# A change to a kernel

A Trainium2 kernel in raw Bass. Each change is traced through the code before it is run; then its result is given, and at the end why.

## The inputs

The reference program's inputs, by name, type and shape:

~~~text
x: float32 [4, 256, 256]
ctx_2048: float32 [4, 64, 256]
mask_BxS2_ik0: int32 [4, 64]
mask_Bx1xSxS2_ff0: float32 [4, 1, 256, 64]
mask_BxS2_bf1: bool [4, 64]
L0_xattn_q_w: float32 [256, 256]
L0_xattn_q_b: float32 [256]
L0_xattn_kv_w: float32 [256, 512]
L0_xattn_kv_b: float32 [512]
L0_xattn_out_w: float32 [256, 256]
L0_xattn_out_b: float32 [256]
L0_xattn_postnorm_w: float32 [256]
L0_xattn_mlp_w1: float32 [256, 1024]
L0_xattn_mlp_b1: float32 [1024]
L0_xattn_mlp_w2: float32 [1024, 256]
L0_xattn_mlp_b2: float32 [256]
L1_xattn_Wq: float32 [256, 256]
L1_xattn_bq: float32 [256]
L1_xattn_Wk: float32 [256, 64]
L1_xattn_bk: float32 [64]
L1_xattn_Wv: float32 [256, 64]
L1_xattn_bv: float32 [64]
L1_xattn_Wo: float32 [256, 256]
L1_xattn_bo: float32 [256]
L1_xattn_gamma: float32 [256]
L1_xattn_beta: float32 [256]
L2_xattn_ln1_scale: float32 [256]
L2_xattn_ln1_offset: float32 [256]
L2_xattn_wq1: float32 [256, 2048]
L2_xattn_bq1: float32 [2048]
L2_xattn_wk1: float32 [256, 2048]
L2_xattn_bk1: float32 [2048]
L2_xattn_wv1: float32 [256, 2048]
L2_xattn_bv1: float32 [2048]
L2_xattn_wo1: float32 [2048, 256]
L2_xattn_bo1: float32 [256]
L2_xattn_bias_k1: float32 [1, 1, 16, 128]
L2_xattn_bias_v1: float32 [1, 1, 16, 128]
L2_xattn_ln2_scale: float32 [256]
L2_xattn_ln2_offset: float32 [256]
L2_xattn_wq2: float32 [256, 2048]
L2_xattn_bq2: float32 [2048]
L2_xattn_wk2: float32 [256, 2048]
L2_xattn_bk2: float32 [2048]
L2_xattn_wv2: float32 [256, 2048]
L2_xattn_bv2: float32 [2048]
L2_xattn_wo2: float32 [2048, 256]
L2_xattn_bo2: float32 [256]
L2_xattn_bias_k2: float32 [1, 1, 16, 128]
L2_xattn_bias_v2: float32 [1, 1, 16, 128]
L2_xattn_ln_mlp_scale: float32 [256]
L2_xattn_ln_mlp_offset: float32 [256]
L2_xattn_w_fc1: float32 [256, 1024]
L2_xattn_b_fc1: float32 [1024]
L2_xattn_w_fc2: float32 [1024, 256]
L2_xattn_b_fc2: float32 [256]
L3_xattn_ln1_w: float32 [256]
L3_xattn_ln1_b: float32 [256]
L3_xattn_q_w: float32 [256, 256]
L3_xattn_q_b: float32 [256]
L3_xattn_k_w: float32 [256, 256]
L3_xattn_k_b: float32 [256]
L3_xattn_v_w: float32 [256, 256]
L3_xattn_v_b: float32 [256]
L3_xattn_cproj_w: float32 [256, 256]
L3_xattn_cproj_b: float32 [256]
L3_xattn_ln2_w: float32 [256]
L3_xattn_ln2_b: float32 [256]
L3_xattn_fc_w: float32 [256, 1024]
L3_xattn_fc_b: float32 [1024]
L3_xattn_proj_w: float32 [1024, 256]
L3_xattn_proj_b: float32 [256]
~~~

## The kernel

This version passes the check below. Parts that the changes do not touch are left out, as marked.

~~~python
from contextlib import ExitStack
import concourse.bass as bass
from concourse import mybir
P = 128
B, S, D, T = 4, 256, 256, 64
NQ = B * S // P
NC = D // P
F = 4 * D
NF = F // P
H0 = 16
H2, DH2 = 16, 128
NK2 = B * T + 1
KEYS0 = S + T
GROUP = 4
DIRECT = 4
TURN_AT = ((10, 14), (4, 6))
STACKS0 = 3
ROWS0 = 49
NEG0 = -1.0e30
NEG3 = -3.4028234663852886e38
SCORES, TURNS = (0, 1), (2,)
ATTENDED, SIDE = (0,), (1,)
ALU = mybir.AluOpType
ACT = mybir.ActivationFunctionType
AX = mybir.AxisListType.X
# ... lines 26 to 29 left out
COLUMNS = [
# ... lines 31 to 40 left out
ROWS = ["L0_out_b", "L0_mlp_b2", "L1_bo", "L1_gamma", "L1_beta", "L2_bo1", "L2_bo2", "L2_b_fc2",
        "L3_cproj_b", "L3_proj_b"]
def column_table():
    at, n = {}, 0
    for name, k in COLUMNS:
        if n // P != (n + k - 1) // P:
            n = -(-n // P) * P
        at[name] = (n, k)
        n += k
    return at
class Ring:
    def __init__(self, filled, drained):
        self.filled, self.drained = filled, drained
        self.uses = [0] * len(filled)
        self.owed = [0] * len(filled)
        self.order = list(range(len(filled)))
        self.tiles = {}
    def take(self, key, drains=1, among=(0, 1, 2)):
        s = next(x for x in self.order if x in among)
        before = self.owed[s]
        self.order.remove(s)
        self.order.append(s)
        self.uses[s] += 1
        self.owed[s] += drains
        self.tiles[key] = (s, self.uses[s], self.owed[s])
        return s, before
    def slot(self, key):
        return self.tiles[key][0]
    def full(self, key):
        s, n, _ = self.tiles[key]
        return self.filled[s], n
    def empty(self, key):
        s, _, n = self.tiles[key]
        return self.drained[s], n
def build(nc, t, out):
    ctx = ExitStack()
    with ctx:
        def sb(name, shape, dt=F32):
            return ctx.enter_context(nc.sbuf_tensor(name, shape, dt))
        def sem(name):
            return ctx.enter_context(nc.semaphore(name))
        parts_dram = nc.dram_tensor("parts_dram", (2 * B, 4, P, KEYS0), F32, kind="Internal").ap()
        maskrow_dram = nc.dram_tensor("maskrow_dram", (B, 2, KEYS0), F32, kind="Internal").ap()
        wide_ps = ctx.enter_context(nc.psum_tensor("wide_ps", [P, 3, 1024], F32))
        narrow_ps = ctx.enter_context(nc.psum_tensor("narrow_ps", [P, 2, 512], F32))
        wide = Ring([sem(f"wide{i}_filled") for i in range(3)], [sem(f"wide{i}_drained") for i in range(3)])
        narrow = Ring([sem(f"narrow{i}_filled") for i in range(2)], [sem(f"narrow{i}_drained") for i in range(2)])
# ... lines 88 to 106 left out
        mx = sb("mx", [P, 3, 16])
# ... lines 108 to 111 left out
        HEAD_ROWS = [(1, GROUP), (32, GROUP)]
# ... lines 113 to 115 left out
        HEAD = 528
        headbuf = sb("headbuf", [P, 2 * HEAD])
        kT2 = headbuf[:, 0:NC * B * T].rearrange("p (c n) -> p c n", c=NC)
        with ExitStack() as twins:
            def twin(name, shape):
                return twins.enter_context(nc.sbuf_tensor(name, shape, F32R))
# ... lines 122 to 129 left out
        qT = xq[:, 0:2048].rearrange("p (c n) -> p c n", c=NC)
        actT = sb("actT", [P, NC, B * S])
        wstream = sb("wstream", [P, 8192])
        scoresb = sb("scoresb", [P, 3, 16 * 65])
        probs = sb("probs", [P, 2, 1024])
        scoresflat = scoresb[:].rearrange("p a n -> p (a n)")
        heads = [headbuf[:, 0:HEAD], headbuf[:, HEAD:2 * HEAD],
                 scoresflat[:, 1024:1024 + HEAD], scoresflat[:, 1024 + HEAD:1024 + 2 * HEAD]]
        mask0i = wsmall[0:B, 1344:1344 + T].bitcast(I32)
        mask3i = wsmall[:, 1280:1280 + B * T // 4].bitcast(U8)
        xparts = [xq_r[:, 0:2048].rearrange("p (c n) -> p c n", c=NC), actT_r]
        with ExitStack() as first:
            def sb0(name, shape, dt=F32R):
                return first.enter_context(nc.sbuf_tensor(name, shape, dt))
            parts0 = sb0("parts0", [P, 2, 2, 2, KEYS0])
            stack0 = sb0("stack0", [P, STACKS0, 2, 4, KEYS0])
            maskrow0 = sb0("maskrow0", [B, 2, KEYS0])
            vpad_mem = sb0("vpad0", [P, 3072], F32)
            vpad0 = [vpad_mem[:, 0:1024], vpad_mem[:, 2048:3072]]
            vctx0 = [vpad_mem[:, 1024 + 256 * b:1280 + 256 * b] for b in range(B)]
            turned_mem = sb0("turned0", [P, 3 * 5 * P], F32)
        region = sb("region", [P, 16416])
        w0 = wstream
        q_w0 = w0[:, 0:512].rearrange("p (c n) -> p c n", c=NC)
        kv_w0 = w0[:, 512:1536].rearrange("p (c two n) -> p c two n", c=NC, two=2)
        out_w0 = w0[:, 1536:2048].rearrange("p (c n) -> p c n", c=NC)
        MLP_LOW = [(2048, 4096), (0, 2048), (0, 2048)]
        MLP_HIGH = [(6144, 0), (4096, 6144), (4096, 6144)]
        def mlp_load(n, which):
            return wstream[:, MLP_LOW[n][which]:MLP_LOW[n][which] + 2048].rearrange("p (c n) -> p c n", c=(NC, NF)[which])
        def mlp_parts(n, which):
            return [wstream_r[:, at[n][which]:at[n][which] + 2048].rearrange("p (c n) -> p c n", c=(NC, NF)[which])
                    for at in (MLP_HIGH, MLP_LOW)]
        def mlp_high(copy, n, chunk):
            which, o = chunk // 2, chunk % 2 * 1024
            high, low = MLP_HIGH[n][which] + o, MLP_LOW[n][which] + o
            return copy(wstream_r[:, high:high + 1024], wstream[:, low:low + 1024])
        def mlp_low(engine, n, chunk):
            which, o = chunk // 2, chunk % 2 * 1024
            high, low = MLP_HIGH[n][which] + o, MLP_LOW[n][which] + o
            return engine.tensor_tensor(wstream_r[:, low:low + 1024], wstream[:, low:low + 1024],
                                        wstream_r[:, high:high + 1024].bitcast(F32), ALU.subtract)
        q_w1 = wsmall[:, 0:512].rearrange("p (c n) -> p c n", c=NC)
        k_w1 = wsmall[:, 512:640].rearrange("p (c n) -> p c n", c=NC)
# ... lines 174 to 177 left out
        G = region[:, 0:NC * H2 * NK2].rearrange("p (c h k) -> p c h k", c=NC, h=H2)
        VW = region[:, 8224:8224 + 8192].rearrange("p (b r n) -> p b r n", b=B, r=8)
        cB = xq[:, 0:H2 * NK2].rearrange("p (h k) -> p h k", h=H2)
        wring = [wstream[:, i * 4096:(i + 1) * 4096].rearrange("p (m n) -> p m n", m=4) for i in range(2)]
        cparts = scoresb_r[:].rearrange("p a n -> p (a n)")[:, 0:1024].rearrange("p (part c n) -> p part c n", part=2, c=NC)
        def kv_weights(a, h):
            g, o = 4 * a + h // GROUP, h % GROUP * P
            at = [w[:, g % 2 * 4096 + 1024:g % 2 * 4096 + 3072].rearrange("p (m c n) -> p m c n", m=2, c=NC)[:, :, :, o:o + P]
                  for w in (wstream, wstream_r)]
            high = probs_r[:, h % 2, 0:512].rearrange("p (m c n) -> p m c n", m=2, c=NC)
            return at[0], high, at[1]
        w3 = [wsmall[:, i * 512:(i + 1) * 512].rearrange("p (c n) -> p c n", c=NC) for i in range(4)]
        kbd3 = region[:, 8192:12288].rearrange("p (c b h k) -> p c b h k", c=NC, b=B, h=8)
        vpad3 = region[:, 12288:13312].rearrange("p (b r n) -> p b r n", b=B, r=8)
        load = {k: sem("loaded_" + k) for k in
                ("x", "xT0", "xT1", "ctxT", "ctxD", "cols", "rows", "mask0", "masks", "q_w0", "k_w0", "v_w0", "out_w0", "mlp0", "w1", "w3", "mlp2", "mlp3")}
        ring_loaded = [sem("ring0_loaded"), sem("ring1_loaded")]
        consts = sem("consts_ready")
        link_dve = sem("dve_step")
        link_pool = sem("pool_step")
        maskrow_ready = sem("maskrow_ready")
        maskrow_written = sem("maskrow_written")
        parts_written = sem("parts_written")
        stack_loaded = sem("stack_loaded")
        stat_ready = sem("stat_ready")
        rstd_ready = sem("rstd_ready")
        xn_ready = sem("xn_ready")
        x2_ready = sem("x2_ready")
        x_split = sem("mlp_input_split")
        w_high = sem("mlp_weights_high")
        w_split = sem("mlp_weights_split")
        hidden_split = sem("hidden_split")
        row_added = sem("row_added")
        vzero = sem("vpad_zeroed")
        kbd_ready = sem("kbd_ready")
        wk_ready = sem("wk_replicated")
        max_ready = sem("max_ready")
        shifted = sem("scores_shifted")
        exp_done = sem("exp_done")
        rcp_ready = sem("rcp_ready")
        prob_ready = sem("probs_normalized")
        bias_key = sem("bias_key_copied")
        hot_ready = sem("bias_values_spread")
        ctx_split = sem("context_split")
        kv_high = sem("kv_weights_high")
        kv_split = sem("kv_weights_split")
        stored = sem("out_stored")
        colrow = column_table()
        def column(name, i=0):
            r = colrow[name][0] + i
            return col[:, r // P, r % P:r % P + 1]
        def row(name):
            i = ROWS.index(name)
            return rows[:, i, :]
# ... lines 232 to 251 left out
        def side0(step):
            if step in EARLY0:
                return ("ln", EARLY0.index(step)), 0
            if step >= 64:
                return (TAIL0[step], B - 1) if step in TAIL0 else (None, None)
            if step < 0 or step % 16 not in SIDE0:
                return None, None
            b, job = step // 16, SIDE0[step % 16]
            if job[0] == "proj":
                return (job, b - 1) if b else (None, None)
            return (job, b + 1) if b + 1 < B else (None, None)
        def piece0(step):
            job, b = side0(step)
            return int(side0(step - 1) == (job, b))
        def side0_done(step):
            job, b = side0(step)
            return (job, b) if job and side0(step + 1) != (job, b) else (None, None)
        def projected0(step):
            if step < 0:
                return None
            job, b = side0(step)
            return 2 * b + job[1] if job and job[0] == "proj" else None
        def late0(step, lag):
            near = step - 1 - lag[1]
            return projected0(near) if near >= 64 else projected0(step - 1 - lag[0]) if step - 1 - lag[0] < 64 else None
# ... lines 277 to 279 left out
        def scores_of(u):
            return scoresb[:].rearrange("p a n -> p (a n)")[:, u % RING0 * 2 * KEYS0:(u % RING0 + 1) * 2 * KEYS0]
        def pair_of(tile, u, o=0):
            o += u % RING0 * 8
            return tile[:].rearrange("p a n -> p (a n)")[:, o:o + 2]
        TURNED0 = 6
        def turned_probs(u):
            if u >= len(units0):
                return probsT[:, u % 2, :]
            i = u % TURNED0
            flat = probsT[:].rearrange("p a n -> p (a n)")
            return flat[:, i * 640:(i + 1) * 640] if i < 3 else turned_mem[:, (i - 3) * 640:(i - 2) * 640]
        def done1(step):
            return units1[step - 3][0] if 0 <= step - 3 < len(units1) and units1[step - 3][1] == 1 else None
        def done2(step):
            return step - 2 if 0 <= step - 2 < NQ else None
        def done3(step):
            return step - 3 if 0 <= step - 3 < NQ else None
        qoff = lambda q: slice(q * P, (q + 1) * P)
        def diagonal(tile, offset, dims, width=None):
            a = tile[:, offset:offset + 1] if len(tile.shape) == 2 else tile[:].rearrange("p a b -> p (a b)")[:, offset:offset + 1]
            return bass.AP(tensor=a.tensor, offset=a.offset, ap=[list(a.ap[0])] + [list(d) for d in dims])
        def colrange(name):
            r, k = colrow[name]
            return col[:, r // P, r % P:r % P + k]
        block = ctx.enter_context(nc.Block())
        @block.tensor
        def _(pe):
            mm = nc.tensor.matmul
            def take_wide(key, drains=1, among=(0, 1, 2)):
                s, before = wide.take(key, drains, among)
                if before:
                    pe.wait_ge(wide.drained[s], before)
                return wide_ps[:, s, :], wide.filled[s]
            def take_narrow(key, drains=1, among=(0, 1)):
                s, before = narrow.take(key, drains, among)
                if before:
                    pe.wait_ge(narrow.drained[s], before)
                return narrow_ps[:, s, :], narrow.filled[s]
            def turn(key, src, ready=None, drains=1, halves=(0, 1), among=(0, 1, 2)):
                for half in halves:
                    ps, filled = take_wide((key, half), drains, among)
                    for j in range(4):
                        q = 4 * half + j
                        if ready:
                            ready(q)
                        for c in range(NC):
                            m = nc.tensor.transpose(ps[:, c * 512 + j * P:c * 512 + (j + 1) * P],
                                                    src[:, q, c * P:(c + 1) * P], ident[:])
                    m.then_inc(filled, 1)
            def norm_turn(k, halves=(0, 1), among=(0, 1, 2)):
                turn(("ln", k), xn, lambda q: pe.wait_ge(xn_ready, k * NQ + q + 1), 2, halves, among)
            def queries(layer, w, src_key):
                for c in range(NC):
                    ps, filled = take_wide(("q", layer, c))
                    for half in range(2):
                        pe.wait_ge(*wide.empty((src_key, half)))
                        for kc in range(NC):
                            m = mm(ps[:, half * 512:(half + 1) * 512], w[:, kc, c * P:(c + 1) * P],
                                   actT[:, kc, half * 512:(half + 1) * 512], start=kc == 0, stop=kc == NC - 1)
                    m.then_inc(filled, 1)
            PARTS = ((0, 0), (1, 0), (0, 1))
# ... lines 342 to 386 left out
            def project(layer, q, w, aokeys):
                ps, filled = take_narrow(("proj", layer, q))
                for key in aokeys:
                    pe.wait_ge(*narrow.empty(key))
                for c in range(NC):
                    m = mm(ps[:, 0:D], qT[:, c, qoff(q)], w[:, c, :], start=c == 0, stop=c == NC - 1)
                m.then_inc(filled, 1)
            def turn_probs(u):
                ps, filled = take_wide(("T", u), among=TURNS)
                pe.wait_ge(prob_ready, probcount[u + 1])
                n = 5 if u < len(units0) else 8
                for j in range(n):
                    m = nc.tensor.transpose(ps[:, j * P:(j + 1) * P], probs[:, u % 2, j * P:(j + 1) * P], ident[:])
                m.then_inc(filled, 1)
            def values_small(layer, wv, nv):
                ps, filled = take_wide(("v", layer), 16 if layer == 1 else 8)
                for b in range(B):
                    for kc in range(NC):
                        m = mm(ps[:, b * nv:(b + 1) * nv], ctxD[:, kc, b, :, :].rearrange("p a k -> p (a k)"),
                               wv[:, kc, :], start=kc == 0, stop=kc == NC - 1)
                m.then_inc(filled, 1)
            def keys_small(layer, wk):
                ps, filled = take_wide(("k", layer), 2)
                for c in range(NC):
                    for kc in range(NC):
                        m = mm(ps[:, c * 256:(c + 1) * 256], wk(kc, c), ctxT[:, kc, :], start=kc == 0, stop=kc == NC - 1)
                m.then_inc(filled, 1)
# ... lines 414 to 422 left out
                def take_side(key, drains, among):
                    if 0 in pieces:
                        side_tile[0] = take_narrow(key, drains, among)
                    return side_tile[0]
# ... lines 427 to 473 left out
            def scores0(u):
                b, r, q = units0[u]
                k = 2 * b + r // 4
                ps, filled = take_wide(("S", u), 2, SCORES)
                if u % 8 == 0:
                    pe.wait_ge(stack_loaded, LOADS0 * (k + 1))
                for i in range(2):
                    at = slice(64 * i, 64 * i + ROWS0)
                    m = mm(ps[:, i * 512:i * 512 + KEYS0], stack0[at, k % STACKS0, 0, r % 4, qoff(q)],
                           stack0[at, k % STACKS0, 1, r % 4, :], start=True, stop=True)
                m.then_inc(filled, 1)
# ... lines 485 to 527 left out
            def scores1(i):
                q, c = units1[i]
                ps, filled = take_wide(("S", base["1"] + i), among=SCORES)
                if i == 0:
                    pe.wait_ge(*wide.empty(("q", 1, 0)))
                    pe.wait_ge(*wide.empty(("q", 1, 1)))
                    pe.wait_ge(kbd_ready, 2)
                for g in range(2):
                    m = mm(ps[:, g * 512:(g + 1) * 512], qT[:, c, qoff(q)], kbd1[:, c, q // 2, 8 * g:8 * g + 8, :],
                           start=True, stop=True)
                m.then_inc(filled, 1)
            def values1(i):
                q, c = units1[i]
                u = base["1"] + i
                ps, filled = take_narrow(("ao", 1, q, c))
                pe.wait_ge(*wide.empty(("T", u)))
                if i == 0:
                    pe.wait_ge(*wide.empty(("v", 1)))
                for j in (0, 2, 4, 6, 1, 3, 5, 7):
                    po = 32 * (j // 2)
                    m = mm(ps[po:po + 32, 0:P], vpad1[:, q // 2, 8 * c + j, :], probsT[:, u % 2, j * P:(j + 1) * P],
                           start=j % 2 == 0, stop=j % 2 == 1)
                m.then_inc(filled, 1)
# ... lines 551 to 561 left out
            def weights2(a, h):
                g = 4 * a + h // GROUP
                wbuf = wring[g % 2]
                return [wbuf[:, m, :].rearrange("p (h n) -> p h n", h=GROUP) for m in (0, 3)]
# ... lines 566 to 614 left out
            def scores2(a, q):
                u = base["2a" if a == 0 else "2b"] + q
                b = q // 2
                ps, filled = take_wide(("S", u), among=SCORES)
                if q == 0:
                    for half in range(2):
                        pe.wait_ge(*wide.empty((("ln", 2 + a), half)))
                for g in range(2):
                    for c in range(NC):
                        m = mm(ps[:, g * 512:(g + 1) * 512], actT[:, c, qoff(q)],
                               G[:, c, 8 * g:8 * g + 8, b * T:(b + 1) * T], start=c == 0, stop=c == NC - 1)
                m.then_inc(filled, 1)
            def scores2_bias(ps, q):
                for c in range(NC):
                    m = mm(ps[:, 0:H2], actT[:, c, qoff(q)], G[:, c, :, NK2 - 1], start=c == 0, stop=c == NC - 1)
                return m
# ... lines 631 to 671 left out
            def scores3(q):
                ps, filled = take_wide(("S", base["3"] + q), among=SCORES)
                if q == 0:
                    pe.wait_ge(*wide.empty(("q", 3, 0)))
                    pe.wait_ge(*wide.empty(("q", 3, 1)))
                    pe.wait_ge(kbd_ready, 4)
                for c in range(NC):
                    m = mm(ps[:, c * 512:(c + 1) * 512], qT[:, c, qoff(q)], kbd3[:, c, q // 2, :, :],
                           start=True, stop=True)
                m.then_inc(filled, 1)
            def values3(q):
                u = base["3"] + q
                ps, filled = take_narrow(("ao", 3, q), 2)
                pe.wait_ge(*wide.empty(("T", u)))
                if q == 0:
                    pe.wait_ge(*wide.empty(("v", 3)))
                for c in range(NC):
                    for j in range(4):
                        m = mm(ps[32 * j:32 * j + 32, c * P:(c + 1) * P], vpad3[:, q // 2, 4 * c + j, :],
                               probsT[:, u % 2, (4 * c + j) * P:(4 * c + j + 1) * P], start=True, stop=True)
                m.then_inc(filled, 1)
# ... lines 693 to 705 left out
        def _(sp):
            def halves(dst, src):
                return dst, src.rearrange("(c p) n -> p c n", p=P)
# ... lines 709 to 715 left out
            sp.dma_start(actT[:, :, S:B * S], xT[:, :, S:B * S]).then_inc(load["xT1"], 16)
            sp.wait_ge(maskrow_ready, 1)
            sp.dma_start(maskrow_dram, maskrow0[:].bitcast(F32)).then_inc(maskrow_written, 16)
            def stacks(k):
                b = k // 2
                for job in ("q", "k"):
                    sp.wait_ge(*narrow.empty(((job, k % 2), b)))
                sp.dma_start(parts_dram[k].rearrange("m p n -> p m n"), parts0[:, k % 2].rearrange("p a b n -> p (a b) n").bitcast(F32)).then_inc(parts_written, 16)
                if k == 0:
                    sp.wait_ge(maskrow_written, 16)
# ... lines 726 to 729 left out
                for i in range(2):
                    sp.dma_start(stack0[64 * i + 48:64 * i + 49, k % STACKS0].bitcast(F32),
                                 maskrow_dram[b:b + 1].unsqueeze(2).broadcast_to([1, 2, 4, KEYS0])).then_inc(stack_loaded, 16)
                sp.wait_ge(parts_written, 16 * (k + 1))
                whole = parts_dram[k]
# ... lines 735 to 785 left out
        def _(act):
            act.dma_start(col[:].rearrange("p a n -> p (a n)"), t["cols"]).then_inc(load["cols"], 16)
            act.dma_start(ctxT[:], t["ctxT"].rearrange("(c p) n -> p c n", p=P)).then_inc(load["ctxT"], 16)
            act.dma_start(mask0i, t["mask_BxS2_ik0"]).then_inc(load["mask0"], 16)
            def evac(dst, src, ring, key, **kw):
                nc.scalar.activation(dst, src, ACT.Identity, **kw).then_inc(ring.drained[ring.slot(key)], 1)
            def turned(key, dst):
                for half in range(2):
                    act.wait_ge(*wide.full((key, half)))
                    evac(dst[:, :, half * 512:(half + 1) * 512],
                         wide_ps[:, wide.slot((key, half)), :].rearrange("p (c n) -> p c n", c=NC), wide, (key, half))
            def norm_turned(k, w, b, halves=(0, 1)):
                for half in halves:
                    key = (("ln", k), half)
                    act.wait_ge(*wide.full(key))
                    for c in range(NC):
                        kw = {"scale": column(w, c)}
                        if b:
                            kw["bias"] = column(b, c)
                        evac(actT[:, c, half * 512:(half + 1) * 512],
                             wide_ps[:, wide.slot(key), c * 512:(c + 1) * 512], wide, key, **kw)
            def queries(layer, b):
                for c in range(NC):
                    key = ("q", layer, c)
                    act.wait_ge(*wide.full(key))
                    evac(qT[:, c, :], wide_ps[:, wide.slot(key), :], wide, key, bias=column(b, c))
            def mlp(n, func, b1, turned):
                act.wait_ge(prob_ready, probcount[base["1"] if n == 0 else base["3"] if n == 1 else len(probcount) - 1])
                for half in range(2):
                    for fp in range(NF // 2):
# ... lines 816 to 820 left out
                        for j in range(2):
                            f = 2 * fp + j
                            nc.scalar.activation(scoresb[:, i % 3, j * 512:(j + 1) * 512],
                                                 wide_ps[:, wide.slot(key), j * 512:(j + 1) * 512], func,
                                                 bias=column(b1, f)).then_inc(wide.drained[wide.slot(key)], 1)
                        if n == 0 and i < 2:
                            mlp_high(nc.scalar.copy, 0, 2 + i).then_inc(w_high, 1)
                        if i == 1:
                            norm_turned(*turned, (1,))
            def probs_turned(u):
                key = ("T", u)
                act.wait_ge(*wide.full(key))
                n = 5 if u < len(units0) else 8
                evac(turned_probs(u)[:, 0:n * P], wide_ps[:, wide.slot(key), 0:n * P], wide, key)
            def side0_copy(job, b):
                key = (job, b)
                if job[0] in ("proj", "v", "vctx"):
                    return
                act.wait_ge(*narrow.full(key))
                if job[0] == "ln":
                    evac(actT[:, job[1], 0:512], narrow_ps[:, narrow.slot(key), :], narrow, key,
                         scale=column("L0_postnorm_w", job[1]))
                    return
                ps = narrow_ps[:, narrow.slot(key), :]
                qk, c = int(job[0] == "k"), job[1]
                k, n = 2 * b + c, (S, KEYS0)[qk]
                if k >= 2:
                    act.wait_ge(parts_written, 16 * (k - 1))
                evac(parts0[:, k % 2, qk, 0, 0:n], ps[:, 0:n], narrow, key, bias=column(f"L0_{job[0]}_b", c))
            def exp0(u):
                key = ("S", u)
                act.wait_ge(max_ready, u + 1)
                if u >= RING0:
                    act.wait_ge(prob_ready, probcount[u - RING0 + 1])
                for i in range(2):
                    nc.scalar.activation(scores_of(u)[:, i * KEYS0:(i + 1) * KEYS0],
                                         wide_ps[:, wide.slot(key), i * 512:i * 512 + KEYS0], ACT.Exp,
                                         scale=1.0 / 16, bias=pair_of(mx, u)[:, i:i + 1],
                                         accum_out=pair_of(sums, u)[:, i:i + 1]).then_inc(wide.drained[wide.slot(key)], 1)
            def exp(u, n):
                if n == 1024:
                    act.wait_ge(max_ready, u + 1)
                    for h in range(DIRECT):
                        nc.scalar.activation(scoresb[:, u % 3, h * T:(h + 1) * T], scoresb[:, u % 3, h * T:(h + 1) * T],
                                             ACT.Exp, bias=negmx[:, u % 3, h:h + 1], accum_out=sums[:, u % 3, h:h + 1])
                    act.wait_ge(shifted, shiftcount[u + 1])
                    nc.scalar.activation(scoresb[:, u % 3, DIRECT * T:n], scoresb[:, u % 3, DIRECT * T:n], ACT.Exp
                                         ).then_inc(exp_done, 1)
                    return
                act.wait_ge(shifted, shiftcount[u + 1])
                nc.scalar.activation(scoresb[:, u % 3, 0:n], scoresb[:, u % 3, 0:n], ACT.Exp).then_inc(exp_done, 1)
            def attended(layer, q, c, vb):
                key = ("ao", layer, q, c)
                act.wait_ge(*narrow.full(key))
                evac(qT[:, c, qoff(q)], narrow_ps[:, narrow.slot(key), 0:P], narrow, key, bias=column(vb, c))
            def keys_small(layer, kb):
                key = ("k", layer)
                act.wait_ge(*wide.full(key))
                for c in range(NC):
                    evac(kT2[:, c, :], wide_ps[:, wide.slot(key), c * 256:(c + 1) * 256], wide, key, bias=column(kb, c))
            act.wait_ge(consts, 2)
            nc.scalar.activation(rcp[:, 0, 0:1], mhalf[:], ACT.Identity)
# ... lines 883 to 916 left out
            def head2(a, h):
                key = ("kvq", a, h)
                act.wait_ge(*wide.full(key))
                ps = wide_ps[:, wide.slot(key), :]
                hb = heads[h % 4]
                evac(hb[:, 0:256], ps[:, 0:256], wide, key, bias=column(f"L2_bk{a + 1}", h))
                evac(hb[:, 257:513], ps[:, 256:512], wide, key, bias=column(f"L2_bv{a + 1}", h))
                nc.scalar.copy(hb[:, 256:257], column(f"L2_bias_k{a + 1}", h)).then_inc(bias_key, 1)
            def weights_high(a, h):
                g = 4 * a + h // GROUP
                if h % GROUP == 0:
                    act.wait_ge(ring_loaded[g % 2], 64 * (g // 2 + 1))
                loaded, high, _ = kv_weights(a, h)
                nc.scalar.copy(high, loaded).then_inc(kv_high, 1)
            def precompute2(a):
# ... lines 932 to 934 left out
                for h in range(H2):
# ... lines 936 to 945 left out
                    nc.scalar.mul(cB[:, h, :], narrow_ps[:, narrow.slot(key), 0:NK2], DH2 ** -0.5
                                  ).then_inc(narrow.drained[narrow.slot(key)], 1)
                    if h % 2 == 1:
                        key = ("VW", a, h // 2)
                        act.wait_ge(*wide.full(key))
                        evac(VW[:, :, h // 2, :], wide_ps[:, wide.slot(key), :].rearrange("p (b n) -> p b n", b=B), wide, key)
            def attend2(a):
                u0 = base["2a" if a == 0 else "2b"]
                for step in range(-2, NQ):
                    if step >= 0:
                        probs_turned(u0 + step)
                    if step + 2 < NQ:
                        exp(u0 + step + 2, 16 * 65)
                    if a == 1 and 2 <= step < 6:
                        if step == 2:
                            act.wait_ge(load["mlp2"], 32)
                            act.wait_ge(*wide.full(("VW", 1, 7)))
                        mlp_high(nc.scalar.copy, 1, step - 2).then_inc(w_high, 1)
# ... lines 964 to 990 left out
        def _(dve):
            v = nc.vector
            chain = [0]
            def link(ins):
                chain[0] += 1
                ins.then_inc(link_dve, 1)
                dve.wait_ge(link_dve, chain[0])
            def stat(k, q):
                src, eps = NORMS[k]
                link(v.bn_stats(stats[:, q, :], src[:, q, :]))
                link(v.bn_aggr(mv[:, q, :], stats[:, q, :]))
                if k == 0:
                    link(v.scalar_tensor_tensor(out=mv[:, q, 1:2], in0=mv[:, q, 0:1], scalar=mv[:, q, 0:1],
                                                in1=mv[:, q, 1:2], op0=ALU.mult, op1=ALU.add))
                v.tensor_scalar_add(veps[:, q:q + 1], mv[:, q, 1:2], eps).then_inc(stat_ready, 1)
            def norm(k, q):
                src, _ = NORMS[k]
                dve.wait_ge(rstd_ready, k * NQ + q + 1)
                if k == 0:
                    ins = v.tensor_scalar(xn[:, q, :], src[:, q, :], rstd[:, q:q + 1], None, ALU.mult)
                else:
                    ins = v.tensor_scalar(xn[:, q, :], src[:, q, :], mv[:, q, 0:1], rstd[:, q:q + 1],
                                          ALU.subtract, ALU.mult)
                ins.then_inc(xn_ready, 1)
            NORMS = [(xB, 1e-6), (xA, 1e-6), (xB, 1e-5), (xB, 1e-5), (xB, 1e-5), (xB, 1e-5), (xB, 1e-5)]
            def stream_norm(k, q, before, key, dst, n):
                if before is not None and k is not None:
                    norm(k, before)
                if q is not None:
                    add_residual(key, dst, q, n)
                    if k is not None:
                        dve.wait_ge(*narrow.empty(key))
                        stat(k, q)
            def add_residual(key, dst, q, n):
                dve.wait_ge(*narrow.full(key))
                dve.wait_ge(row_added, n * NQ + q + 1)
                v.tensor_tensor(dst[:, q, :], narrow_ps[:, narrow.slot(key), 0:D], dst[:, q, :], ALU.add
                                ).then_inc(narrow.drained[narrow.slot(key)], 1)
            def weights_low(n, chunk):
                dve.wait_ge(w_high, 4 * n + chunk + 1)
                mlp_low(v, n, chunk).then_inc(w_split, 1)
            def x_parts(n, half, ready):
                for key in ready:
                    dve.wait_ge(*key)
                cols = slice(half * 512, (half + 1) * 512)
                v.tensor_copy(xparts[0][:, :, cols], actT[:, :, cols]).then_inc(x_split, 1)
                dve.wait_ge(x_split, 2 * (2 * n + half) + 1)
                v.tensor_tensor(xparts[1][:, :, cols], actT[:, :, cols], xparts[0][:, :, cols].bitcast(F32), ALU.subtract
                                ).then_inc(x_split, 1)
            def mlp(n, k, residual):
                for half in range(2):
                    if half:
                        dve.wait_ge(*narrow.full(("down", n, NQ // 2 - 1)))
                    for fp in range(NF // 2):
# ... lines 1045 to 1047 left out
                        link(v.tensor_copy(high, src))
                        v.tensor_tensor(low, src, high.bitcast(F32), ALU.subtract).then_inc(hidden_split, 1)
                        if half == 0 and fp < 2 and n != 1:
                            weights_low(n, 2 + fp)
                        if half == 0 and fp == 1:
                            x_parts(n, 1, [wide.empty((("ln", k), 1))])
                    for q in range(half * NQ // 2, (half + 1) * NQ // 2):
                        residual(q)
            def front(u, n, scale, addend, n_scores, bias=None):
                key = ("S", u)
                dve.wait_ge(*wide.full(key))
                dve.wait_ge(prob_ready, probcount[u - 2])
                s3 = scoresb[:, u % 3, 0:16 * n_scores].rearrange("p (h k) -> p h k", h=16)
                v.scalar_tensor_tensor(out=s3[:, :, 0:T], in0=wide_ps[:, wide.slot(key), :].rearrange("p (h k) -> p h k", h=16),
                                       scalar=scale, in1=addend, op0=ALU.mult, op1=ALU.add
                                       ).then_inc(wide.drained[wide.slot(key)], 1)
                dve.wait_ge(*wide.empty(key))
                if bias:
                    dve.wait_ge(*narrow.empty(bias))
                if bias:
                    v.tensor_reduce(mx[:, u % 3, :], s3, AX, ALU.max).then_inc(max_ready, 1)
                else:
                    link(v.tensor_reduce(mx[:, u % 3, :], s3, AX, ALU.max))
                    v.tensor_scalar(negmx[:, u % 3, :], mx[:, u % 3, 0:DIRECT], -1.0, None, ALU.mult).then_inc(max_ready, 1)
            def middle(u, n_scores):
                dve.wait_ge(exp_done, shiftcount[u + 1])
                s3 = scoresb[:, u % 3, 0:16 * n_scores].rearrange("p (h k) -> p h k", h=16)
                first = DIRECT if n_scores == T else 0
                link(v.tensor_reduce(sums[:, u % 3, first:], s3[:, first:], AX, ALU.add))
                v.reciprocal(rcp[:, u % 3, :], sums[:, u % 3, :]).then_inc(rcp_ready, 1)
            v.memset(parts0[:, :, 0, :, S:KEYS0].bitcast(F32), 0.0)
            v.memset(maskrow0[:, 0, :].bitcast(F32), 1.0)
            link(v.memset(maskrow0[:, 1, :].bitcast(F32), 0.0))
            dve.wait_ge(load["mask0"], 16)
            v.tensor_scalar(maskrow0[:, 1, S:KEYS0], mask0i, 0, NEG0, ALU.is_equal, ALU.mult).then_inc(maskrow_ready, 1)
            link(v.memset(bvhot[:].rearrange("p a b -> p (a b)"), 0.0))
            def side0_copy(job, b):
                if job[0] in ("proj", "ln"):
                    return
                key = (job, b)
                dve.wait_ge(*narrow.full(key))
                ps = narrow_ps[:, narrow.slot(key), :]
                done = narrow.drained[narrow.slot(key)]
                if job[0] in ("q", "k"):
                    qk, c = int(job[0] == "k"), job[1]
                    k, n = 2 * b + c, (S, KEYS0)[qk]
                    _, drained = narrow.empty(key)
                    dve.wait_ge(done, drained - 1)
                    v.scalar_tensor_tensor(out=parts0[:, k % 2, qk, 1, 0:n], in0=ps[:, 0:n],
                                           scalar=column(f"L0_{job[0]}_b", c),
                                           in1=parts0[:, k % 2, qk, 0, 0:n].bitcast(F32), op0=ALU.add, op1=ALU.subtract
                                           ).then_inc(done, 1)
                    return
                if job[0] == "v":
                    if b < 2:
                        dve.wait_ge(vzero, b + 1)
                    for kb in range(2):
                        v.tensor_copy(diagonal(vpad0[b % 2], kb * 512, [(64, 8), (48, 2), (1, 16)]),
                                      ps[:, kb * 256:(kb + 1) * 256].rearrange("p (a i d) -> p a i d", a=8, i=2)
                                      ).then_inc(done, 1)
                    return
                for g in range(2):
                    for i in range(2):
                        dst = diagonal(vctx0[2 * job[1] + g], 16 * i, [(32, 8), (1, 16)])
                        src = ps[:, g * D:(g + 1) * D].rearrange("p (a two d) -> p a two d", a=8, two=2)[:, :, i, :]
                        v.tensor_copy(dst[64 * i:64 * i + 64], src[64 * i:64 * i + 64]).then_inc(done, 1)
            def front0(u):
                b, r, q = units0[u]
                key = ("S", u)
                dve.wait_ge(*wide.full(key))
                ps = wide_ps[:, wide.slot(key), :].rearrange("p (i n) -> p i n", i=2)
                if u >= RING0:
                    dve.wait_ge(*wide.empty(("S", u - RING0)))
                link(v.tensor_reduce(pair_of(mx, u, 4), ps[:, :, 0:KEYS0], AX, ALU.max))
                v.tensor_scalar(pair_of(mx, u), pair_of(mx, u, 4), -1.0 / 16, None, ALU.mult).then_inc(max_ready, 1)
            def middle0(u):
                dve.wait_ge(*wide.empty(("S", u)))
                v.reciprocal(pair_of(rcp, u), pair_of(sums, u)).then_inc(rcp_ready, 1)
            dve.wait_ge(load["cols"], 16)
            for job in START0:
                side0_copy(job, 0)
            n0 = len(units0)
            for step in range(-AHEAD0, n0 + 8):
                if step + AHEAD0 < n0:
                    front0(step + AHEAD0)
                if 0 <= step + AHEAD0 - 1 < n0:
                    middle0(step + AHEAD0 - 1)
                job, b = side0_done(step - 1)
                if job:
                    side0_copy(job, b)
                if step in (22, 38):
                    weights_low(0, step // 38)
                if step == EARLY0[1] + 3:
                    x_parts(0, 0, [narrow.empty((("ln", c), 0)) for c in range(NC)])
                q = projected0(step - 1)
                stream_norm(0, q, late0(step, NORM0), ("proj", 0, q), xB, 0)
            mlp(0, 0, lambda q: add_residual(("down", 0, q), xA, q, 1))
            dve.wait_ge(load["masks"], 32)
            link(v.tensor_scalar(mask3[:].rearrange("p b k -> p (b k)"), mask3i, 0, NEG3, ALU.is_equal, ALU.mult))
            def kv_low(a, h):
                dve.wait_ge(kv_high, a * H2 + h + 1)
                loaded, high, low = kv_weights(a, h)
                for m in range(2):
                    ins = v.tensor_tensor(low[:, m], loaded[:, m], high[:, m].bitcast(F32), ALU.subtract)
                ins.then_inc(kv_split, 1)
            def split_operands(a):
                dve.wait_ge(prob_ready, probcount[base["2a" if a == 0 else "2b"]])
                link(v.tensor_copy(cparts[:, 0], ctxT[:]))
                v.tensor_tensor(cparts[:, 1], ctxT[:], cparts[:, 0].bitcast(F32), ALU.subtract).then_inc(ctx_split, 1)
                for h in range(2):
                    kv_low(a, h)
            def spread_bias_values(a):
                v.tensor_copy(diagonal(bvhot, 0, [(4 * 32 + 1, GROUP), (32, GROUP)]),
                              colrange(f"L2_bias_v{a + 1}").rearrange("p (g j) -> p g j", j=GROUP)).then_inc(hot_ready, 1)
            link(v.memset(probsb[:].rearrange("p a n -> p (a n)"), 0.0))
            spread_bias_values(0)
# ... lines 1164 to 1166 left out
            for b in range(B):
                for c in range(NC):
                    for i in range(2):
                        dst = diagonal(region, b * 512 + c * 256 + 8 * i, [(64, 4), (48, 2), (1, 8)])
                        src = ps[:, b * 64 + c * 32:b * 64 + (c + 1) * 32].rearrange("p (k d) -> p k d", d=8).unsqueeze(2).broadcast_to([P, 4, 2, 8])
                        v.tensor_copy(dst[64 * i:64 * i + 64], src[64 * i:64 * i + 64]
                                      ).then_inc(wide.drained[wide.slot(("v", 1))], 1)
            n1 = len(units1)
            for step in range(-2, n1 + 4):
# ... lines 1176 to 1185 left out
            def bias_values(a, h):
                key = ("kvq", a, h)
                dve.wait_ge(*wide.full(key))
                v.tensor_tensor(vwb[:, :], wide_ps[:, wide.slot(key), 512:768], vwb[:, :], ALU.add
                                ).then_inc(wide.drained[wide.slot(key)], 1)
            def precompute2(a):
                link(v.memset(vwb[:], 0.0))
                bias_values(a, 0)
                for h in range(H2):
# ... lines 1195 to 1200 left out
                    v.tensor_copy(G[:, :, h, :], wide_ps[:, wide.slot(key), :].rearrange("p (c n) -> p c n", c=NC)[:, :, 0:NK2]
                                  ).then_inc(wide.drained[wide.slot(key)], 1)
                    if a == 0 and 3 <= h < 3 + NQ:
                        dve.wait_ge(x2_ready, h - 2)
# ... lines 1205 to 1207 left out
            def attend2(a, rows_before):
                u0 = base["2a" if a == 0 else "2b"]
                for step in range(-2, NQ + 3):
# ... lines 1211 to 1215 left out
                    if step - 1 < NQ:
# ... lines 1217 to 1219 left out
                        if step + 2 < NQ:
                            u = u0 + step + 2
                            dve.wait_ge(prob_ready, probcount[u - 2])
                            v.scalar_tensor_tensor(out=scoresb[:, u % 3, 0:16 * 65].rearrange("p (h k) -> p h k", h=16)[:, :, T],
                                                   in0=ps[:, 0:16], scalar=DH2 ** -0.5, in1=cB[:, :, NK2 - 1],
                                                   op0=ALU.mult, op1=ALU.add).then_inc(narrow.drained[narrow.slot(key)], 1)
                        if step - 1 >= 0:
                            v.tensor_copy(probsbT[:, (u0 + step - 1) % 2, :], ps[:, P:2 * P]
                                          ).then_inc(narrow.drained[narrow.slot(key)], 1)
                    if step + 2 < NQ:
                        q = step + 2
# ... lines 1231 to 1248 left out
            for b in range(B):
                for i in range(2):
                    dst = diagonal(region, 12288 + b * 256 + 16 * i, [(P, NC), (32, 4), (1, 16)])
                    src = ps[:, b * 256:(b + 1) * 256].rearrange("p (c j two d) -> p c j two d", c=NC, two=2, d=16)[:, :, :, i, :]
                    v.tensor_copy(dst[64 * i:64 * i + 64], src[64 * i:64 * i + 64]
                                  ).then_inc(wide.drained[wide.slot(("v", 3))], 1)
            mlp(1, 4, lambda q: stream_norm(5, q, q - 1 if q else None, ("down", 1, q), xB, 5))
            norm(5, NQ - 1)
# ... lines 1257 to 1269 left out
        def _(pool):
            g = nc.gpsimd
            chain = [0]
            def link(ins):
                chain[0] += 1
                ins.then_inc(link_pool, 1)
                pool.wait_ge(link_pool, chain[0])
            def head_mask(tile, width, heads_):
                link(g.memset(tile[:], 1.0))
                link(g.affine_select(out=tile[:], in_=tile[:], compare_op=ALU.is_ge, fill=0.0, base=0,
                                     pattern=[[-width, heads_]], channel_multiplier=1))
                link(g.affine_select(out=tile[:], in_=tile[:], compare_op=ALU.is_ge, fill=0.0, base=width - 1,
                                     pattern=[[width, heads_]], channel_multiplier=-1))
            def add_row(q, dst, src, name):
                g.tensor_tensor(dst[:, q, :], src[:, q, :], row(name), ALU.add).then_inc(row_added, 1)
            def rstd_of(k, q):
                pool.wait_ge(stat_ready, k * NQ + q + 1)
                g.tensor_tensor(rstd[:, q:q + 1], veps[:, q:q + 1], mhalf[:], ALU.pow).then_inc(rstd_ready, 1)
            def stream_norm(k, q, before, name):
                if q is not None:
                    rstd_of(k, q)
                if before is not None and name:
                    pool.wait_ge(xn_ready, k * NQ + before + 1)
                    add_row(before, xB, xB, name)
            def shift(u, n_scores):
                pool.wait_ge(max_ready, u + 1)
                s3 = scoresb[:, u % 3, 0:16 * n_scores].rearrange("p (h k) -> p h k", h=16)
                first = DIRECT if n_scores == T else 0
                g.tensor_tensor(s3[:, first:], s3[:, first:],
                                mx[:, u % 3, first:].unsqueeze(2).broadcast_to([P, 16 - first, n_scores]), ALU.subtract
                                ).then_inc(shifted, 1)
            def normalize(u, n_scores):
                pool.wait_ge(rcp_ready, u + 1)
                pool.wait_ge(*wide.full(("T", u - 2)))
                s3 = scoresb[:, u % 3, 0:16 * n_scores].rearrange("p (h k) -> p h k", h=16)
                g.tensor_tensor(probs[:, u % 2, :].rearrange("p (h k) -> p h k", h=16), s3[:, :, 0:T],
                                rcp[:, u % 3, :].unsqueeze(2).broadcast_to([P, 16, T]), ALU.mult).then_inc(prob_ready, 1)
                if n_scores > T:
                    g.tensor_tensor(diagonal(probsb, u % 2 * P, HEAD_ROWS),
                                    s3[:, :, T].rearrange("p (g j) -> p g j", j=GROUP),
                                    rcp[:, u % 3, :].rearrange("p (g j) -> p g j", j=GROUP), ALU.mult).then_inc(prob_ready, 1)
            def normalize0(u):
                pool.wait_ge(rcp_ready, u + 1)
                if u >= 2:
                    pool.wait_ge(*wide.full(("T", u - 2)))
                s3 = scores_of(u).rearrange("p (i k) -> p i k", i=2)
                for lo, hi, o in ((0, S, 0), (S, KEYS0, 2 * S)):
                    n = hi - lo
                    g.tensor_tensor(probs[:, u % 2, o:o + 2 * n].rearrange("p (i k) -> p i k", i=2), s3[:, :, lo:hi],
                                    pair_of(rcp, u).unsqueeze(2).broadcast_to([P, 2, n]), ALU.mult).then_inc(prob_ready, 1)
            def spread_keys(layer, kbd, mask, heads_):
                pool.wait_ge(*wide.empty(("k", layer)))
                for c in range(NC):
                    g.tensor_tensor(kbd[:, c],
                                    kT2[:, c, :].rearrange("p (b k) -> p b k", b=B).unsqueeze(2).broadcast_to([P, B, heads_, T]),
                                    mask[:].unsqueeze(1).unsqueeze(3).broadcast_to([P, B, heads_, T]), ALU.mult
                                    ).then_inc(kbd_ready, 1)
# ... lines 1327 to 1357 left out
            for q in range(NQ):
                add_row(q, xA, xA, "L1_bo")
            def attend(first, n, n_scores, k, done, name):
                for step in range(-2, n + 4):
                    if 0 <= step < n:
                        normalize(first + step, n_scores)
                    if step + 2 < n:
                        shift(first + step + 2, n_scores)
                    stream_norm(k, done(step), done(step - 1), name)
            attend(base["1"], len(units1), T, 1, done1, None)
            for q in range(NQ):
                pool.wait_ge(xn_ready, NQ + q + 1)
                link(g.tensor_tensor(xn[:, q, :], xn[:, q, :], row("L1_gamma"), ALU.mult))
                g.tensor_tensor(xB[:, q, :], xn[:, q, :], row("L1_beta"), ALU.add).then_inc(x2_ready, 1)
            for q in range(NQ + 1):
                stream_norm(2, q if q < NQ else None, q - 1 if q else None, "L2_bo1")
# ... lines 1374 to 1381 left out
def kernel(**inputs):
# ... lines 1383 to 1393 left out
    def by_dim(a):
        return a.reshape(-1, NC, 4, 2, 16).transpose(0, 1, 3, 4, 2).reshape(-1, D)
# ... lines 1396 to 1409 left out
    for name, value in values.items():
# ... lines 1411 to 1414 left out
        args[name] = nc.dram_tensor("in_" + name, a.shape, mybir.dt.from_np(a.dtype), kind="ExternalInput").ap()
    out = nc.dram_tensor("out", (B, S, D), F32, kind="ExternalOutput").ap()
# ... lines 1417 to 1420 left out
~~~

## The check

Each version is built for the chip and then run in the instruction-level simulator with its race detector on. The run must end, and the outputs must be finite and agree with the reference within bounds. A version can fail by a data race, a semaphore race, a deadlock, NaN or inf, wrong values, a read of memory that it has not written, or a refusal by the build. The simulator fills memory that was never written with NaN and refuses most reads of bytes that still belong to an earlier tile.

## Change 1, to the kernel above

~~~diff
--- before.py
+++ after.py
@@ -148,6 +148,8 @@
             vpad0 = [vpad_mem[:, 0:1024], vpad_mem[:, 2048:3072]]
             vctx0 = [vpad_mem[:, 1024 + 256 * b:1280 + 256 * b] for b in range(B)]
             turned_mem = sb0("turned0", [P, 3 * 5 * P], F32)
+            scaled0 = sb0("scaled0", [P, S], F32)
+            bias0 = sb0("bias0", [P, NC], F32)
         region = sb("region", [P, 16416])
         w0 = wstream
         q_w0 = w0[:, 0:512].rearrange("p (c n) -> p c n", c=NC)
@@ -198,6 +200,7 @@
         maskrow_ready = sem("maskrow_ready")
         maskrow_written = sem("maskrow_written")
         parts_written = sem("parts_written")
+        bias0_ready = sem("bias0_ready")
         stack_loaded = sem("stack_loaded")
         stat_ready = sem("stat_ready")
         rstd_ready = sem("rstd_ready")
@@ -846,7 +849,12 @@
                 k, n = 2 * b + c, (S, KEYS0)[qk]
                 if k >= 2:
                     act.wait_ge(parts_written, 16 * (k - 1))
-                evac(parts0[:, k % 2, qk, 0, 0:n], ps[:, 0:n], narrow, key, bias=column(f"L0_{job[0]}_b", c))
+                if qk:
+                    evac(parts0[:, k % 2, 1, 0, :], ps[:, 0:n], narrow, key, bias=column("L0_k_b", c))
+                else:
+                    if k == 0:
+                        act.wait_ge(bias0_ready, 1)
+                    evac(parts0[:, k % 2, 0, 0, 0:n], ps[:, 0:n], narrow, key, bias=bias0[:, c:c + 1], scale=-1.0 / 16)
             def exp0(u):
                 key = ("S", u)
                 act.wait_ge(max_ready, u + 1)
@@ -855,7 +863,7 @@
                 for i in range(2):
                     nc.scalar.activation(scores_of(u)[:, i * KEYS0:(i + 1) * KEYS0],
                                          wide_ps[:, wide.slot(key), i * 512:i * 512 + KEYS0], ACT.Exp,
-                                         scale=1.0 / 16, bias=pair_of(mx, u)[:, i:i + 1],
+                                         scale=-1.0, bias=pair_of(mx, u)[:, i:i + 1],
                                          accum_out=pair_of(sums, u)[:, i:i + 1]).then_inc(wide.drained[wide.slot(key)], 1)
             def exp(u, n):
                 if n == 1024:
@@ -1079,7 +1087,7 @@
             v.memset(maskrow0[:, 0, :].bitcast(F32), 1.0)
             link(v.memset(maskrow0[:, 1, :].bitcast(F32), 0.0))
             dve.wait_ge(load["mask0"], 16)
-            v.tensor_scalar(maskrow0[:, 1, S:KEYS0], mask0i, 0, NEG0, ALU.is_equal, ALU.mult).then_inc(maskrow_ready, 1)
+            v.tensor_scalar(maskrow0[:, 1, S:KEYS0], mask0i, 0, -NEG0 / 16, ALU.is_equal, ALU.mult).then_inc(maskrow_ready, 1)
             link(v.memset(bvhot[:].rearrange("p a b -> p (a b)"), 0.0))
             def side0_copy(job, b):
                 if job[0] in ("proj", "ln"):
@@ -1093,6 +1101,11 @@
                     k, n = 2 * b + c, (S, KEYS0)[qk]
                     _, drained = narrow.empty(key)
                     dve.wait_ge(done, drained - 1)
+                    if not qk:
+                        link(v.tensor_scalar(scaled0[:], ps[:, 0:S], column("L0_q_b", c), -1.0 / 16, ALU.add, ALU.mult))
+                        v.tensor_tensor(parts0[:, k % 2, 0, 1, 0:S], scaled0[:], parts0[:, k % 2, 0, 0, 0:S].bitcast(F32),
+                                        ALU.subtract).then_inc(done, 1)
+                        return
                     v.scalar_tensor_tensor(out=parts0[:, k % 2, qk, 1, 0:n], in0=ps[:, 0:n],
                                            scalar=column(f"L0_{job[0]}_b", c),
                                            in1=parts0[:, k % 2, qk, 0, 0:n].bitcast(F32), op0=ALU.add, op1=ALU.subtract
@@ -1118,12 +1131,12 @@
                 ps = wide_ps[:, wide.slot(key), :].rearrange("p (i n) -> p i n", i=2)
                 if u >= RING0:
                     dve.wait_ge(*wide.empty(("S", u - RING0)))
-                link(v.tensor_reduce(pair_of(mx, u, 4), ps[:, :, 0:KEYS0], AX, ALU.max))
-                v.tensor_scalar(pair_of(mx, u), pair_of(mx, u, 4), -1.0 / 16, None, ALU.mult).then_inc(max_ready, 1)
+                v.tensor_reduce(pair_of(mx, u), ps[:, :, 0:KEYS0], AX, ALU.min).then_inc(max_ready, 1)
             def middle0(u):
                 dve.wait_ge(*wide.empty(("S", u)))
                 v.reciprocal(pair_of(rcp, u), pair_of(sums, u)).then_inc(rcp_ready, 1)
             dve.wait_ge(load["cols"], 16)
+            v.tensor_scalar(bias0[:], colrange("L0_q_b"), -1.0 / 16, None, ALU.mult).then_inc(bias0_ready, 1)
             for job in START0:
                 side0_copy(job, 0)
             n0 = len(units0)
~~~

### Trace

1. Hunks in order.
- Adds SBUF `scaled0` [128, 256] fp32 and `bias0` [128, 2] fp32 inside the `first` scope, before `region`.
- Adds semaphore `bias0_ready`.
- ScalarE `side0_copy`: the k job writes `parts0[:, k % 2, 1, 0, :]`; the q job uses `bias0`, scale -1/16, and waits on `bias0_ready` at k == 0.
- `exp0`: scale 1/16 becomes -1.0.
- `maskrow0[:, 1, S:KEYS0]`: masked value becomes -NEG0/16.
- VectorE `side0_copy`, q job: a linked write of `scaled0` from PSUM, then a subtract into `parts0[:, k % 2, 0, 1, 0:S]`; touches `link_dve`, `done`.
- `front0`: one min reduce into `pair_of(mx, u)`; the `link` and the `tensor_scalar` go.
- VectorE writes `bias0` after `load["cols"]` and increments `bias0_ready`.

2. Arithmetic. The queries become q' = -(ps + b)/16, so a score is s' = -s/16. ScalarE computes func(scale*in + bias): high part = -ps/16 + bias0 with bias0 = -b/16. VectorE computes (ps + b)*(-1/16) and subtracts the high part. Powers of two scale exactly, so high + low = q'. The mask row adds 1 * 6.25e28 to a masked s'. The min of s' equals -max(s)/16, the old bias value. Exp(-s' + min s') = Exp((s - max)/16). A masked key gives exp(-6.25e28) = 0. The first S keys have mask 0 from the memset, so the min stays finite.

3. k job shape. KEYS0 = 256 + 64 = 320 = n, so `:` equals `0:n`. Identical access.

4. Space and aliasing. The additions are 1024 + 8 bytes per partition. Scope `first` before: parts0 2560, stack0 3*2*4*320 = 7680, maskrow0 640, vpad 3072, turned 1920 elements, total 15872 elements = 63488 bytes. After: 64520 bytes. `region` is 16416*4 = 65664 bytes and is allocated once the scope closes, so the peak does not grow. `scaled0` then lies near elements 15872 to 16128 of `region` and `bias0` just after, if both start at the same base. That is inside `VW` (8224 to 16416), whose printed writer is the ScalarE evac in `precompute2`. Is that write ordered after the last `scaled0` access? The last q job's subtract increments `done`, `stacks` waits for it, `scores0` waits for `stack_loaded`, and the VW evac waits on `wide.full(("VW", a, h // 2))`, a later matmul. The Trainium skill, page "TensorE: Matmul & The Clock Gate", states that matmuls start and end in program order. The chain holds. `kbd3` and `vpad3` end at 13312 and the layer-1 copies at offset 2048, below the new tiles. Lines 174 to 177 are left out.

5. `bias0`: writer before reader? VectorE: `dve.wait_ge(load["cols"], 16)`, then the write with `.then_inc(bias0_ready, 1)`. `colrange("L0_q_b")` has as many columns as COLUMNS gives (left out); `column(..., c)` uses c in 0..1, matching NC = 2. ScalarE waits only at k = 2b + c = 0, job ("q", 0), b = 0. Could ("q", 1) of b = 0 be issued first? START0 is left out. `stacks(0)` needs ("q", 0) and ("k", 0) first, which fits q0 coming ahead of q1, but the printed lines do not show it. Every q job of b ≥ 1 follows, covered by the one wait. One increment, one wait value 1: unambiguous. The write depends only on the cols DMA and earlier VectorE waits (`load["mask0"]`), so no cycle forms.

6. PSUM bank of the q job. ScalarE reads the narrow slot and increments `done`; VectorE has `dve.wait_ge(done, drained - 1)` before its PSUM read, so the two engines never share the bank at once. The PSUM read is now the `tensor_scalar`, which increments `link_dve`; the following subtract increments `done` after the link wait. The count on `done` stays one from ScalarE, one from VectorE, and PE refills the bank only after the second, which is later than the PSUM read. Operands: one PSUM tensor input, an SBUF pointer scalar, an immediate. The subtract has two SBUF inputs, both starting at partition 0, and writes the float32r `parts0` view with fp32 inputs, as `mlp_low` writes `wstream_r`; the high part is read through `.bitcast(F32)`.

7. `scaled0` read after write. The Trainium skill, page "VectorE: DVE Perf Modes", warns that a same-engine read after write needs a semaphore. `link(...)` supplies it. The high part in `parts0` is covered by the `drained - 1` wait.

8. `scaled0` write after read. One buffer serves q jobs k = 0..7. Job k's subtract reads it and increments `done`; job k+1's `tensor_scalar` overwrites it. Is there a wait that proves the read complete? For k ≥ 2, job k's wait `done ≥ drained - 1` implies ScalarE's evac, which waited `parts_written ≥ 16*(k - 1)`; that DMA followed `narrow.empty` of ("q", k-2). This orders job k-2 before job k, not job k-1. For k-1 to k: if both jobs use the same narrow slot, PE's `take_narrow` waited on `narrow.drained[s]` for the earlier job, and `narrow.full(key)` carries that. With two slots and a k job between q0 and q1, the least-recently-used ring returns q1 to q0's slot; during the steps the side jobs appear confined to SIDE = (1,), a single slot. START0, SIDE0 and the `among` of `side_product0` are left out. Independently of slots, any later VectorE `link` wait between the jobs passes only after a later instruction on the in-order VectorE queue finished. The exposed case is q0 and q1 back to back in different slots at start: a write directly behind a read on one engine. The Trainium skill does not say that this pair is unsafe; the printed lines leave it open.

9. `front0`. Old `link` removed; what did it carry? It ordered the reduce before the `tensor_scalar` that is also removed. Now the reduce itself increments `max_ready`, once per u, and `exp0` waits for u + 1. That wait also keeps ScalarE's PSUM read after VectorE's read of the same banks. `mx` write after read: slot u % RING0 was read by `exp0(u - RING0)`, and `dve.wait_ge(*wide.empty(("S", u - RING0)))` precedes the write; both Exp instructions increment it (drains 2). `link_dve` counts come from `chain`, which adjusts to eight added links and the removed ones. Did other accesses lean on the removed link? `middle0` waits on `wide.empty`; `norm` on `rstd_ready`; `add_residual` on `row_added`; `stat` follows `narrow.empty(key)`; `x_parts` waits `x_split`. The v copies for b ≥ 2 overwrite buffers read by PE, guarded through `narrow.full`. The start memset of `parts0[:, :, 0, :, S:KEYS0]` is followed by two links and is disjoint from columns 0:S. The offset-4 scratch of `mx` is now unused; layer 1 overwrites `mx` before reading.

10. Weighing. No fault certain on every schedule follows from the printed lines. Values are equivalent, space fits under `region`, counts are unchanged. The possible faults, in order: the `scaled0` overwrite between consecutive q jobs in different slots (step 8), then a q1 job issued before the `bias0_ready` wait (step 5). The riskiest new access is the `scaled0` write, closed by `dve.wait_ge(*narrow.full(key))` when the slot is reused. The forecast is a pass.

Verdict before the run: it passes the check (chance of passing: 66 in 100).

### Result

The version passed the check.

## Why change 1 passed

A near version failed with a data race:

~~~text
PsumBankConflict: PSUM bank conflict (core 0): Activation READ(narrow_ps) and the earlier DVE READ(narrow_ps) both use PSUM bank 6, partitions 0-31, and nothing orders them: the earlier instruction is DVE instruction #7 and engine Activation is only synchronized with DVE instructions through #6.
[cut]
~~~

From that version to this one:

~~~diff
--- before.py
+++ after.py
@@ -1101,11 +1101,10 @@
                     k, n = 2 * b + c, (S, KEYS0)[qk]
                     _, drained = narrow.empty(key)
+                    dve.wait_ge(done, drained - 1)
                     if not qk:
                         link(v.tensor_scalar(scaled0[:], ps[:, 0:S], column("L0_q_b", c), -1.0 / 16, ALU.add, ALU.mult))
-                        dve.wait_ge(done, drained - 1)
                         v.tensor_tensor(parts0[:, k % 2, 0, 1, 0:S], scaled0[:], parts0[:, k % 2, 0, 0, 0:S].bitcast(F32),
                                         ALU.subtract).then_inc(done, 1)
                         return
-                    dve.wait_ge(done, drained - 1)
                     v.scalar_tensor_tensor(out=parts0[:, k % 2, qk, 1, 0:n], in0=ps[:, 0:n],
                                            scalar=column(f"L0_{job[0]}_b", c),
~~~

The exposed place is the new VectorE read of PSUM in the q job: `link(v.tensor_scalar(scaled0[:], ps[:, 0:S], ...))`. ScalarE's `evac(parts0[:, k % 2, 0, 0, 0:n], ps[:, 0:n], narrow, key, ...)` reads the same narrow slot, and both engines are released by the same `narrow.full(key)`.

The deciding rule comes from the Trainium skill, page "PSUM — Partial Sum Buffer": two engines on one bank and quadrant at once raise a collision error, reads against reads included, and colliding readers mostly get wrong data. The message applies the same rule.

`dve.wait_ge(done, drained - 1)` keeps it right. It stands ahead of `if not qk:` and passes only after ScalarE's evac has incremented `done`; the remaining increment is VectorE's own. It also covers the subtract's read of the high part in `parts0`.

The near version had that wait below the `tensor_scalar`. It then guarded only the subtract, which touches SBUF alone. The message reports an Activation read and an earlier DVE read of `narrow_ps`, bank 6, partitions 0-31, unordered. DVE instruction #7 is likely that `tensor_scalar`: two unlinked memsets, a linked memset, the mask write, the `bvhot` memset and the `bias0` write make six before it, and `bias0_ready` synchronizes ScalarE through #6. The k job, with its wait still ahead of `scalar_tensor_tensor`, was guarded in both versions.

The trace in hindsight. The forecast was right, and step 6 decided it by quoting the wait ahead of the PSUM read.

Step 10 ranked the `scaled0` overwrite as the riskiest access; the near version shows that the PSUM read of step 6 was the exposed one.

Step 4 rested on a guessed shared base for `region` and the `first` scope. Steps 5 and 8 rested on the left-out START0, SIDE0 and slot choice of the side jobs. The result settles both doubts for the simulator: it reports no race on the `scaled0` overwrite and no early read of `bias0`. A chip run: not run.

To carry over. When one VectorE instruction that reads PSUM is split in two, check that the wait keeping it off the bank ScalarE also reads stands before the instruction that now reads PSUM, not only before the one that consumes ScalarE's output.
